# Batched four-layer graph attention network with normalisation and residual sums

A Trainium2 kernel in Tile, and a series of changes to it. Each change is traced through the code, then its result is given.

The kernel takes each batch's `x` tile through four graph-attention layers in SBUF and adds every layer's output to that tile; the inputs have N = H = 512, F = 256 and NH = 4, so `NT` is 4, `KF` is 2 and `TP` is 2. TensorE transposes and multiplies into the PSUM tags `tr`, `mm` and `av`; ScalarE and VectorE evacuate PSUM and compute the softmax, and GpSimd adds the masks. Two Python generators, one for even and one for odd batches, are advanced in turn from yield to yield, the first one 40 yields ahead, and this fixes the order in which the code writes its instructions. The semaphores follow from reads and writes of tiles. The tiles of one tag share `bufs` slots, and a slot returns when its tile's last access is done.

## The inputs

The reference program's inputs, by name, type and shape:

~~~text
x: float32 [32, 512, 256]
adj: int32 [512, 512]
L0_gnn_W: float32 [256, 256]
L0_gnn_a: float32 [512, 1]
L1_gnn_W: float32 [256, 256]
L1_gnn_a: float32 [512, 1]
L2_gnn_W: float32 [256, 256]
L2_gnn_a: float32 [4, 128]
L3_gnn_mlp1_w: float32 [256, 512]
L3_gnn_mlp1_b: float32 [512]
L3_gnn_mlp2_w: float32 [512, 256]
L3_gnn_mlp2_b: float32 [256]
L3_gnn_W_fc: float32 [512, 512]
L3_gnn_a_fc: float32 [1024, 1]
L3_gnn_W_hand: float32 [256, 256]
L3_gnn_a_hand: float32 [512, 1]
~~~

## The kernel

This version passes the check below.

~~~python
from contextlib import ExitStack
import concourse.bass as bass
import concourse.tile as tile
from concourse import mybir
from concourse.masks import make_identity
from concourse._compat import with_exitstack
FP = mybir.dt.float32
BF = mybir.dt.bfloat16
I32 = mybir.dt.int32
AF = mybir.ActivationFunctionType
OP = mybir.AluOpType
AX = mybir.AxisListType
NEG = -1.0e30
EPS = 1.0e-5
LEAD = 40
@with_exitstack
def kernel_body(
    ctx: ExitStack,
    tc: tile.TileContext,
    x: bass.AP,
    adj: bass.AP,
    w0: bass.AP,
    a0: bass.AP,
    w1: bass.AP,
    a1: bass.AP,
    w2: bass.AP,
    a2: bass.AP,
    mlp1_w: bass.AP,
    mlp1_b: bass.AP,
    mlp2_w: bass.AP,
    mlp2_b: bass.AP,
    w_fc: bass.AP,
    a_fc: bass.AP,
    w_hand: bass.AP,
    a_hand: bass.AP,
    out: bass.AP,
):
    nc = tc.nc
    B, N, F = x.shape
    P = 128
    NT = N // P
    KF = F // P
    H = mlp1_w.shape[1]
    KH = H // P
    NH = a2.shape[0]
    D = F // NH
    const = ctx.enter_context(tc.tile_pool(name="const", bufs=1))
    work = ctx.enter_context(tc.tile_pool(name="work", bufs=2))
    psum = ctx.enter_context(tc.tile_pool(name="psum", bufs=1, space=bass.MemoryType.PSUM))
    def bank_tr():
        return psum.tile([P, NT, P], FP, tag="tr", name="tr", bufs=3)
    def bank_mm():
        return psum.tile([P, N], FP, tag="mm", name="mm", bufs=2)
    def bank_av():
        return psum.tile([P, N], FP, tag="av", name="av", bufs=3)
    ident = const.tile([P, P], FP, name="ident")
    make_identity(nc, ident)
    neg_half = const.tile([P, NT], FP, name="neg_half")
    nc.vector.memset(neg_half, -0.5)
    minus1 = const.tile([P, 1], FP, name="minus1")
    nc.vector.memset(minus1, -1.0)
    def load_x(b):
        t = work.tile([P, NT, F], FP, tag="x", name="x", bufs=4)
        nc.sync.dma_start(t, x[b].rearrange("(t p) f -> p t f", p=P))
        return t
    xts = {0: load_x(0), 1: load_x(1)}
    adj_sb = work.tile([P, NT, N], I32, tag="u", name="adj", bufs=3)
    nc.sync.dma_start(adj_sb, adj.rearrange("(t p) j -> p t j", p=P))
    m_pos = const.tile([P, NT, N], BF, name="m_pos")
    nc.vector.tensor_scalar(m_pos, adj_sb, 0.0, NEG, op0=OP.is_le, op1=OP.mult)
    m_nz = const.tile([P, NT, N], BF, name="m_nz")
    nc.vector.tensor_scalar(m_nz, adj_sb, 0.0, NEG, op0=OP.is_equal, op1=OP.mult)
    m_self = const.tile([P, NT, N], BF, name="m_self")
    nc.gpsimd.affine_select(
        out=m_self, in_=m_pos, pattern=[[P, NT], [-1, N]], base=0, channel_multiplier=1,
        compare_op=OP.not_equal, fill=0.0,
    )
    row_nz = const.tile([P, NT], FP, name="row_nz")
    nc.vector.tensor_reduce(row_nz, m_nz, AX.X, OP.max)
    nc.vector.tensor_scalar(row_nz, row_nz, -0.5, None, op0=OP.is_gt)
    def load_w(w, name, extra):
        kt, cols = w.shape[0] // P, w.shape[1]
        t = const.tile([P, kt, cols + extra], FP, name=name)
        nc.sync.dma_start(t[:, :, :cols], w.rearrange("(k p) f -> p k f", p=P))
        return t
    def project(dst, wt, a_cols, cols):
        kt, ft, n = wt.shape[1], cols // P, dst.shape[2]
        for k in range(kt):
            p = bank_tr()
            for f in range(ft):
                nc.tensor.transpose(p[:, f, :], wt[:, k, f * P:(f + 1) * P], ident)
            wT = work.tile([P, NT, P], FP, tag="e", name="wT", bufs=4)
            nc.scalar.copy(wT[:, :ft, :], p[:, :ft, :])
            q = bank_mm()
            for f in range(ft):
                nc.tensor.matmul(q[:, :n], wT[:, f, :], a_cols[:, f, :], start=(f == 0), stop=(f == ft - 1))
            nc.vector.tensor_copy(dst[:, k, :], q[:, :n])
    def load_a(a, name):
        ft = a.shape[0] // (2 * P)
        t = const.tile([P, ft, 2], FP, name=name)
        for s in range(2):
            nc.sync.dma_start(
                t[:, :, s:s + 1],
                a[s * ft * P:(s + 1) * ft * P, :].rearrange("(t p) o -> p t o", p=P),
            )
        return t
    W0 = load_w(w0, "W0", 2)
    project(W0[:, :, F:], W0, load_a(a0, "A0"), F)
    W1 = load_w(w1, "W1", 2)
    project(W1[:, :, F:], W1, load_a(a1, "A1"), F)
    W2 = load_w(w2, "W2", 2 * NH)
    A2 = const.tile([P, KF, 2 * NH], FP, name="A2")
    nc.vector.memset(A2, 0.0)
    for h in range(NH):
        t, r = divmod(h * D, P)
        for s in range(2):
            nc.sync.dma_start(
                A2[r:r + D, t, s * NH + h:s * NH + h + 1],
                a2[h:h + 1, s * D:(s + 1) * D].rearrange("o d -> d o"),
            )
    project(W2[:, :, F:], W2, A2, F)
    WM1 = load_w(mlp1_w, "WM1", 0)
    WFC = load_w(w_fc, "WFC", 2)
    project(WFC[:, :, H:], WFC, load_a(a_fc, "AFC"), H)
    WM2 = load_w(mlp2_w, "WM2", 0)
    WHA = load_w(w_hand, "WHA", 2)
    project(WHA[:, :, F:], WHA, load_a(a_hand, "AHA"), F)
    b1 = const.tile([P, KH], FP, name="b1")
    b2 = const.tile([P, KF], FP, name="b2")
    with nc.allow_non_contiguous_dma(reason="bias vectors onto partitions"):
        nc.sync.dma_start(b1, mlp1_b.rearrange("(t p) -> p t", p=P))
        nc.sync.dma_start(b2, mlp2_b.rearrange("(t p) -> p t", p=P))
    def small(shape, name):
        return work.tile([P] + shape, FP, tag=name, name=name, bufs=4)
    def norm_t(xt):
        st = small([NT, 6], "st")
        mv = small([NT, 2], "mv")
        for t in range(NT):
            nc.vector.bn_stats(st[:, t, :], xt[:, t, :])
            nc.vector.bn_aggr(mv[:, t, :], st[:, t, :])
        ve = small([NT], "ve")
        nc.gpsimd.tensor_scalar_add(ve, mv[:, :, 1], EPS)
        rs = small([NT], "rs")
        nc.gpsimd.tensor_tensor(rs, ve, neg_half, OP.pow)
        yield
        xn = work.tile([P, NT, F], FP, tag="xn", name="xn")
        for t in range(NT):
            nc.vector.tensor_scalar(
                xn[:, t, :], xt[:, t, :], mv[:, t, 0:1], rs[:, t:t + 1], op0=OP.subtract, op1=OP.mult
            )
        hT = work.tile([P, KF, N], FP, tag="hT", name="hT")
        for k in range(KF):
            p = bank_tr()
            for t in range(NT):
                nc.tensor.transpose(p[:, t, :], xn[:, t, k * P:(k + 1) * P], ident)
            nc.scalar.activation(hT[:, k, :], p.rearrange("p t i -> p (t i)"), AF.Relu)
        yield
        return hT
    def linear(inT, w, cols):
        kt = inT.shape[1]
        hs = work.tile([P, NT, cols], FP, tag="hs", name="hs")
        for t in range(NT):
            n = min(cols, N)
            p = bank_mm()
            for k in range(kt):
                nc.tensor.matmul(
                    p[:, :n], inT[:, k, t * P:(t + 1) * P], w[:, k, :n], start=(k == 0), stop=(k == kt - 1)
                )
            if t % 2 == 0:
                nc.scalar.copy(hs[:, t, :n], p[:, :n])
            else:
                nc.vector.tensor_copy(hs[:, t, :n], p[:, :n])
            yield
        if cols > N:
            r = cols - N
            p = bank_mm()
            for t in range(NT):
                for k in range(kt):
                    nc.tensor.matmul(
                        p[:, t * r:(t + 1) * r], inT[:, k, t * P:(t + 1) * P], w[:, k, N:],
                        start=(k == 0), stop=(k == kt - 1),
                    )
            nc.vector.tensor_copy(hs[:, :, N:], p[:, :NT * r].rearrange("p (t r) -> p t r", r=r))
        return hs
    def linear_t(inT, w, bias, name):
        kt, ft = inT.shape[1], w.shape[2] // P
        o = work.tile([P, ft, N], FP, tag=name, name=name, bufs=2)
        for f in range(ft):
            p = bank_mm()
            for k in range(kt):
                nc.tensor.matmul(p, w[:, k, f * P:(f + 1) * P], inT[:, k, :], start=(k == 0), stop=(k == kt - 1))
            nc.scalar.activation(o[:, f, :], p, AF.Relu, bias=bias[:, f:f + 1])
            yield
        return o
    def attention(hs, i_col, j_col, alpha, mask):
        s_i = hs[:, :, i_col]
        p = bank_tr()
        for t in range(NT):
            nc.tensor.transpose(p[:, t, :], hs[:, t, j_col:j_col + 1].to_broadcast([P, P]), ident)
        sj = work.tile([P, N], FP, tag="sj", name="sj", bufs=3)
        nc.scalar.copy(sj, p.rearrange("p t i -> p (t i)"))
        yield
        asi = small([NT], "asi")
        nc.vector.tensor_scalar_mul(asi, s_i, alpha)
        nz = small([NT], "nz")
        nm = small([NT], "nm")
        if mask is None:
            mx = small([1], "mx1")
            nc.vector.tensor_reduce(mx, sj, AX.X, OP.max)
            nc.vector.tensor_scalar(nz, s_i, mx, -1.0, op0=OP.add, op1=OP.mult)
            rows = [sj] * NT
        else:
            u = work.tile([P, NT, N], FP, tag="u", name="u", bufs=3)
            for t in range(NT):
                nc.gpsimd.tensor_add(u[:, t, :], sj, mask[:, t, :])
            mx = small([NT], "mx")
            nc.vector.tensor_reduce(mx, u, AX.X, OP.max)
            nc.vector.scalar_tensor_tensor(nz, mx, -1.0, s_i, op0=OP.mult, op1=OP.subtract)
            rows = [u[:, t, :] for t in range(NT)]
        nc.vector.scalar_tensor_tensor(nm, nz, alpha, nz, op0=OP.mult, op1=OP.min)
        yield
        w = work.tile([P, NT, N], FP, tag="w", name="w")
        den = small([NT], "den")
        for t in range(NT):
            e = work.tile([P, N], FP, tag="e", name="e", bufs=4)
            nc.scalar.activation(e, rows[t], AF.Identity, bias=asi[:, t:t + 1], scale=alpha)
            nc.vector.scalar_tensor_tensor(e, rows[t], hs[:, t, i_col:i_col + 1], e, op0=OP.add, op1=OP.max)
            nc.scalar.activation(w[:, t, :], e, AF.Exp, bias=nm[:, t:t + 1], accum_out=den[:, t:t + 1])
            if t % 2:
                yield
        rden = small([NT], "rden")
        nc.vector.reciprocal(rden, den)
        wT = work.tile([P, NT, N], FP, tag="wT", name="wT")
        for j in range(NT):
            p = bank_tr()
            for t in range(NT):
                nc.tensor.transpose(p[:, t, :], w[:, t, j * P:(j + 1) * P], ident)
            src = p.rearrange("p t i -> p (t i)")
            if j % 2 == 0:
                nc.vector.tensor_copy(wT[:, j, :], src)
            else:
                nc.scalar.copy(wT[:, j, :], src)
            if j % 2:
                yield
        return wT, rden
    def aggregate(p, wT, hs, t, c0, c1):
        for j in range(NT):
            nc.tensor.matmul(
                p, wT[:, j, t * P:(t + 1) * P], hs[:, j, c0:c1], start=(j == 0), stop=(j == NT - 1)
            )
    def ytile():
        return work.tile([P, N], FP, tag="y", name="y", bufs=8)
    def etile():
        return work.tile([P, N], FP, tag="el", name="el", bufs=4)
    def elu_plus1(y, twice):
        q = etile()
        nc.vector.tensor_scalar_min(q, y, 0.0)
        nc.scalar.activation(q, q, AF.Exp)
        if twice:
            nc.scalar.activation(q, q, AF.Exp, bias=minus1)
        nc.vector.scalar_tensor_tensor(y, y, 0.0, q, op0=OP.max, op1=OP.add)
    TP = N // F
    def averages(wT, rden, hs, t0):
        p = bank_av()
        for i in range(TP):
            aggregate(p[:, i * F:(i + 1) * F], wT, hs, t0 + i, 0, F)
        y = ytile()
        for i in range(TP):
            s = rden[:, t0 + i:t0 + i + 1]
            nc.vector.tensor_scalar_mul(y[:, i * F:(i + 1) * F], p[:, i * F:(i + 1) * F], s)
        return y
    def rows_of(xt, t0):
        return xt[:, t0:t0 + TP, :].rearrange("p t f -> p (t f)")
    def layer0(xt):
        hs = yield from linear((yield from norm_t(xt)), W0, F + 2)
        wT, rden = yield from attention(hs, F, F + 1, 0.2, m_self)
        for t0 in range(0, NT, TP):
            y = averages(wT, rden, hs, t0)
            elu_plus1(y, False)
            xr = rows_of(xt, t0)
            nc.vector.scalar_tensor_tensor(xr, y, -1.0, xr, op0=OP.add, op1=OP.add)
            yield
    def layer1(xt):
        hs = yield from linear((yield from norm_t(xt)), W1, F + 2)
        wT, rden = yield from attention(hs, F, F + 1, 0.01, m_nz)
        for t0 in range(0, NT, TP):
            y = averages(wT, rden, hs, t0)
            xr = rows_of(xt, t0)
            nc.vector.scalar_tensor_tensor(xr, y, 0.0, xr, op0=OP.max, op1=OP.add)
            yield
    def layer2(xt):
        hs = yield from linear((yield from norm_t(xt)), W2, F + 2 * NH)
        ys = [ytile() for _ in range(0, NT, TP)]
        for h in range(NH):
            wT, rden = yield from attention(hs, F + h, F + NH + h, 0.2, m_nz)
            rz = small([NT], "rz")
            nc.vector.tensor_mul(rz, rden, row_nz)
            p = bank_av()
            for t in range(NT):
                aggregate(p[:, t * D:(t + 1) * D], wT, hs, t, h * D, (h + 1) * D)
            for i, y in enumerate(ys):
                t0 = i * TP
                nc.vector.tensor_mul(
                    y.rearrange("p (t f) -> p t f", f=F)[:, :, h * D:(h + 1) * D],
                    p[:, t0 * D:(t0 + TP) * D].rearrange("p (t d) -> p t d", d=D),
                    rz[:, t0:t0 + TP].unsqueeze(2).to_broadcast([P, TP, D]),
                )
            yield
        for i, y in enumerate(ys):
            elu_plus1(y, False)
            xr = rows_of(xt, i * TP)
            nc.vector.scalar_tensor_tensor(xr, y, -1.0, xr, op0=OP.add, op1=OP.add)
            yield
    def layer3(xt):
        oT = yield from linear_t((yield from norm_t(xt)), WM1, b1, "oT")
        hs = yield from linear(oT, WFC, H + 2)
        wT, rden = yield from attention(hs, H, H + 1, 0.2, None)
        ys = []
        for t in range(NT):
            p = bank_av()
            aggregate(p, wT, hs, t, 0, H)
            y = ytile()
            nc.vector.tensor_scalar_mul(y, p, rden[:, t:t + 1])
            elu_plus1(y, True)
            ys.append(y)
            yield
        for f in range(KH):
            p = bank_tr()
            for t in range(NT):
                nc.tensor.transpose(p[:, t, :], ys[t][:, f * P:(f + 1) * P], ident)
            nc.vector.scalar_tensor_tensor(
                oT[:, f, :], p.rearrange("p t i -> p (t i)"), -1.0, oT[:, f, :], op0=OP.add, op1=OP.add
            )
        yield
        rT = yield from linear_t(oT, WM2, b2, "rT")
        hs = yield from linear(rT, WHA, F + 2)
        wT, rden = yield from attention(hs, F, F + 1, 0.2, m_pos)
        for t0 in range(0, NT, TP):
            y = averages(wT, rden, hs, t0)
            elu_plus1(y, True)
            p = bank_tr()
            pf = p.rearrange("p t i -> p (t i)")
            for i in range(TP):
                for k in range(KF):
                    nc.tensor.transpose(
                        p[:, i * KF + k, :], rT[:, k, (t0 + i) * P:(t0 + i + 1) * P], ident
                    )
            nc.vector.scalar_tensor_tensor(y, pf, -1.0, y, op0=OP.add, op1=OP.add)
            xr = rows_of(xt, t0)
            nc.vector.scalar_tensor_tensor(xr, y, 0.0, xr, op0=OP.max, op1=OP.add)
            yield
    def batch(b):
        xt = xts.pop(b)
        if b + 2 < B:
            xts[b + 2] = load_x(b + 2)
        for layer in (layer0, layer1, layer2, layer3):
            yield from layer(xt)
        nc.sync.dma_start(out[b].rearrange("(t p) f -> p t f", p=P), xt)
    def stream(first):
        for b in range(first, B, 2):
            yield from batch(b)
    lead, trail = stream(0), stream(1)
    for _ in range(LEAD):
        next(lead)
    live = [lead, trail]
    while live:
        for g in list(live):
            if next(g, live) is live:
                live.remove(g)
_INS = [
    "x", "adj", "L0_gnn_W", "L0_gnn_a", "L1_gnn_W", "L1_gnn_a", "L2_gnn_W", "L2_gnn_a",
    "L3_gnn_mlp1_w", "L3_gnn_mlp1_b", "L3_gnn_mlp2_w", "L3_gnn_mlp2_b",
    "L3_gnn_W_fc", "L3_gnn_a_fc", "L3_gnn_W_hand", "L3_gnn_a_hand",
]
def kernel(**inputs):
    import numpy as _np
    import concourse.bacc as _bacc
    from concourse.bass_utils import run_bass_kernel_spmd as _run
    nc = _bacc.Bacc("TRN2", target_bir_lowering=False, num_devices=1)
    arrays, args = {}, []
    for name in _INS:
        a = _np.ascontiguousarray(inputs[name])
        arrays[f"in_{name}_dram"] = a
        args.append(
            nc.dram_tensor(f"in_{name}_dram", a.shape, mybir.dt.from_np(a.dtype), kind="ExternalInput").ap()
        )
    args.append(nc.dram_tensor("out_0_dram", arrays["in_x_dram"].shape, FP, kind="ExternalOutput").ap())
    with tile.TileContext(nc) as tc:
        kernel_body(tc, *args)
    r = _run(nc, [arrays], core_ids=[0])
    return r.results[0]["out_0_dram"]
~~~

## The check

Each version is built for the chip and then run in the instruction-level simulator with its race detector on. The run must end, and the outputs must be finite and agree with the reference within bounds. A version can fail by a data race (a PSUM bank conflict among them), a semaphore race, a deadlock, NaN or inf, wrong values, a read of memory that it has not written, or a refusal by the build. The simulator fills memory that was never written with NaN and refuses most reads of bytes that still belong to an earlier tile. Tile gives a tile its slot at its first write; tiles of one tag take their slots in the order in which the code first writes them, while other ready work may be reordered; a deadlock over slots is found when the kernel is built.

## Change 1, to the kernel above

~~~diff
--- before.py
+++ after.py
@@ -12,7 +12,8 @@
 AX = mybir.AxisListType
 NEG = -1.0e30
 EPS = 1.0e-5
-LEAD = 40
+NS = 3
+LEAD = 22
 @with_exitstack
 def kernel_body(
     ctx: ExitStack,
@@ -63,8 +64,8 @@
         t = work.tile([P, NT, F], FP, tag="x", name="x", bufs=4)
         nc.sync.dma_start(t, x[b].rearrange("(t p) f -> p t f", p=P))
         return t
-    xts = {0: load_x(0), 1: load_x(1)}
-    adj_sb = work.tile([P, NT, N], I32, tag="u", name="adj", bufs=3)
+    xts = {b: load_x(b) for b in range(NS)}
+    adj_sb = work.tile([P, NT, N], I32, tag="u", name="adj", bufs=2)
     nc.sync.dma_start(adj_sb, adj.rearrange("(t p) j -> p t j", p=P))
     m_pos = const.tile([P, NT, N], BF, name="m_pos")
     nc.vector.tensor_scalar(m_pos, adj_sb, 0.0, NEG, op0=OP.is_le, op1=OP.mult)
@@ -158,7 +159,7 @@
         return hT
     def linear(inT, w, cols):
         kt = inT.shape[1]
-        hs = work.tile([P, NT, cols], FP, tag="hs", name="hs")
+        hs = work.tile([P, NT, cols], FP, tag="hs", name="hs", bufs=3)
         for t in range(NT):
             n = min(cols, N)
             p = bank_mm()
@@ -192,7 +193,7 @@
             nc.scalar.activation(o[:, f, :], p, AF.Relu, bias=bias[:, f:f + 1])
             yield
         return o
-    def attention(hs, i_col, j_col, alpha, mask):
+    def logits(hs, i_col, j_col, alpha, mask):
         s_i = hs[:, :, i_col]
         p = bank_tr()
         for t in range(NT):
@@ -210,7 +211,7 @@
             nc.vector.tensor_scalar(nz, s_i, mx, -1.0, op0=OP.add, op1=OP.mult)
             rows = [sj] * NT
         else:
-            u = work.tile([P, NT, N], FP, tag="u", name="u", bufs=3)
+            u = work.tile([P, NT, N], FP, tag="u", name="u", bufs=2)
             for t in range(NT):
                 nc.gpsimd.tensor_add(u[:, t, :], sj, mask[:, t, :])
             mx = small([NT], "mx")
@@ -219,6 +220,8 @@
             rows = [u[:, t, :] for t in range(NT)]
         nc.vector.scalar_tensor_tensor(nm, nz, alpha, nz, op0=OP.mult, op1=OP.min)
         yield
+        return rows, asi, nm
+    def weights(hs, i_col, alpha, rows, asi, nm):
         w = work.tile([P, NT, N], FP, tag="w", name="w")
         den = small([NT], "den")
         for t in range(NT):
@@ -243,6 +246,9 @@
             if j % 2:
                 yield
         return wT, rden
+    def attention(hs, i_col, j_col, alpha, mask):
+        lg = yield from logits(hs, i_col, j_col, alpha, mask)
+        return (yield from weights(hs, i_col, alpha, *lg))
     def aggregate(p, wT, hs, t, c0, c1):
         for j in range(NT):
             nc.tensor.matmul(
@@ -291,8 +297,12 @@
     def layer2(xt):
         hs = yield from linear((yield from norm_t(xt)), W2, F + 2 * NH)
         ys = [ytile() for _ in range(0, NT, TP)]
+        ahead = yield from logits(hs, F, F + NH, 0.2, m_nz)
         for h in range(NH):
-            wT, rden = yield from attention(hs, F + h, F + NH + h, 0.2, m_nz)
+            lg = ahead
+            if h + 1 < NH:
+                ahead = yield from logits(hs, F + h + 1, F + NH + h + 1, 0.2, m_nz)
+            wT, rden = yield from weights(hs, F + h, 0.2, *lg)
             rz = small([NT], "rz")
             nc.vector.tensor_mul(rz, rden, row_nz)
             p = bank_av()
@@ -351,18 +361,21 @@
             yield
     def batch(b):
         xt = xts.pop(b)
-        if b + 2 < B:
-            xts[b + 2] = load_x(b + 2)
+        if b + NS < B:
+            xts[b + NS] = load_x(b + NS)
         for layer in (layer0, layer1, layer2, layer3):
             yield from layer(xt)
         nc.sync.dma_start(out[b].rearrange("(t p) f -> p t f", p=P), xt)
     def stream(first):
-        for b in range(first, B, 2):
+        for b in range(first, B, NS):
             yield from batch(b)
-    lead, trail = stream(0), stream(1)
-    for _ in range(LEAD):
-        next(lead)
-    live = [lead, trail]
+    live = []
+    for i in range(NS):
+        live.append(stream(i))
+        if i + 1 < NS:
+            for _ in range(LEAD):
+                for g in live:
+                    next(g)
     while live:
         for g in list(live):
             if next(g, live) is live:
~~~

The change interleaves three streams set apart by `LEAD` rounds, splits `attention` into `logits` and `weights`, computes each `layer2` head's logits one head ahead, and sets `u` to two buffers and `hs` to three. Two things are to be checked: whether two `u` slots suffice for every order in which three streams hold and request them, and whether each `x` prefetch gets one of four slots without a circular wait.

`layer2` codes `logits` of head h+1 before `weights` of head h, so a stream holds two `u` tiles until `weights` has read its last row block. `layer0` and `layer1` take 14 advances each, which puts head 3's `u` in stream 0's advance 52 and the `e` tiles of head 2's `weights` in 53 and 54, two in each. Stream 2 runs 2 × 22 = 44 advances behind. Its `layer0` writes `u` in its advance 8, the same round as 52 but after stream 0.

Heads 2 and 3 of stream 0 then fill both `u` slots, and stream 2's `u` waits. Head 2's slot comes free only after advance 54. The `e` tiles of 54 follow, in code order, those of stream 2's advance 9, which read the missing `u`. So `u` waits for `e`, and `e` waits for `u`. Unreleased `asi` tiles pile up behind this.

The first three `x` tiles and batch 3's prefetch fill four slots. Batch 4's load waits for batch 0's store, which needs no later `x`. That is no circle of its own, but batch 0 has stopped, so the store never comes.

Verdict: it deadlocks.

Result: the version deadlocked.

~~~text
DeadlockException: Deadlock detected!
Tile x_483 (needed by I-484, InstDMACopy from kernel.py::65) is waiting for a slot of tag 'x' (without tag= or offset=, a tile's tag is its name) of pool 'work' (bufs=4); all of that tag's slots are held by x_254, x_73, x_75, x_77.
Tile u_1191 (needed by I-1192, InstTensorTensor from kernel.py::216) is waiting for a slot of tag 'u' (without tag= or offset=, a tile's tag is its name) of pool 'work' (bufs=2); all of that tag's slots are held by u_1160, u_931.
Tile asi_1438 (needed by I-1439, InstTensorScalarPtr from kernel.py::205) is waiting for a slot of tag 'asi' (without tag= or offset=, a tile's tag is its name) of pool 'work' (bufs=4); all of that tag's slots are held by asi_1156, asi_1187, asi_1364, asi_927.
[cut]
~~~

## Change 2, to the kernel above

~~~diff
--- before.py
+++ after.py
@@ -10,9 +10,10 @@
 AF = mybir.ActivationFunctionType
 OP = mybir.AluOpType
 AX = mybir.AxisListType
-NEG = -1.0e30
+NEG = -(2.0 ** 100)
 EPS = 1.0e-5
-LEAD = 40
+NS = 3
+LEAD = 27
 @with_exitstack
 def kernel_body(
     ctx: ExitStack,
@@ -48,7 +49,7 @@
     work = ctx.enter_context(tc.tile_pool(name="work", bufs=2))
     psum = ctx.enter_context(tc.tile_pool(name="psum", bufs=1, space=bass.MemoryType.PSUM))
     def bank_tr():
-        return psum.tile([P, NT, P], FP, tag="tr", name="tr", bufs=3)
+        return psum.tile([P, NT, P], FP, tag="tr", name="tr", bufs=4)
     def bank_mm():
         return psum.tile([P, N], FP, tag="mm", name="mm", bufs=2)
     def bank_av():
@@ -158,7 +159,7 @@
         return hT
     def linear(inT, w, cols):
         kt = inT.shape[1]
-        hs = work.tile([P, NT, cols], FP, tag="hs", name="hs")
+        hs = work.tile([P, NT, cols], FP, tag="hs", name="hs", bufs=NS)
         for t in range(NT):
             n = min(cols, N)
             p = bank_mm()
@@ -192,7 +193,7 @@
             nc.scalar.activation(o[:, f, :], p, AF.Relu, bias=bias[:, f:f + 1])
             yield
         return o
-    def attention(hs, i_col, j_col, alpha, mask):
+    def logits(hs, i_col, j_col, alpha, mask):
         s_i = hs[:, :, i_col]
         p = bank_tr()
         for t in range(NT):
@@ -209,8 +210,9 @@
             nc.vector.tensor_reduce(mx, sj, AX.X, OP.max)
             nc.vector.tensor_scalar(nz, s_i, mx, -1.0, op0=OP.add, op1=OP.mult)
             rows = [sj] * NT
+            u = work.tile([P, NT, N], FP, tag="u", name="w", bufs=4)
         else:
-            u = work.tile([P, NT, N], FP, tag="u", name="u", bufs=3)
+            u = work.tile([P, NT, N], FP, tag="u", name="u", bufs=4)
             for t in range(NT):
                 nc.gpsimd.tensor_add(u[:, t, :], sj, mask[:, t, :])
             mx = small([NT], "mx")
@@ -219,7 +221,8 @@
             rows = [u[:, t, :] for t in range(NT)]
         nc.vector.scalar_tensor_tensor(nm, nz, alpha, nz, op0=OP.mult, op1=OP.min)
         yield
-        w = work.tile([P, NT, N], FP, tag="w", name="w")
+        return rows, u, asi, nm
+    def weights(hs, i_col, alpha, rows, w, asi, nm):
         den = small([NT], "den")
         for t in range(NT):
             e = work.tile([P, N], FP, tag="e", name="e", bufs=4)
@@ -243,6 +246,9 @@
             if j % 2:
                 yield
         return wT, rden
+    def attention(hs, i_col, j_col, alpha, mask):
+        lg = yield from logits(hs, i_col, j_col, alpha, mask)
+        return (yield from weights(hs, i_col, alpha, *lg))
     def aggregate(p, wT, hs, t, c0, c1):
         for j in range(NT):
             nc.tensor.matmul(
@@ -251,7 +257,7 @@
     def ytile():
         return work.tile([P, N], FP, tag="y", name="y", bufs=8)
     def etile():
-        return work.tile([P, N], FP, tag="el", name="el", bufs=4)
+        return work.tile([P, N], FP, tag="el", name="el", bufs=3)
     def elu_plus1(y, twice):
         q = etile()
         nc.vector.tensor_scalar_min(q, y, 0.0)
@@ -291,8 +297,12 @@
     def layer2(xt):
         hs = yield from linear((yield from norm_t(xt)), W2, F + 2 * NH)
         ys = [ytile() for _ in range(0, NT, TP)]
+        ahead = yield from logits(hs, F, F + NH, 0.2, m_nz)
         for h in range(NH):
-            wT, rden = yield from attention(hs, F + h, F + NH + h, 0.2, m_nz)
+            lg = ahead
+            if h + 1 < NH:
+                ahead = yield from logits(hs, F + h + 1, F + NH + h + 1, 0.2, m_nz)
+            wT, rden = yield from weights(hs, F + h, 0.2, *lg)
             rz = small([NT], "rz")
             nc.vector.tensor_mul(rz, rden, row_nz)
             p = bank_av()
@@ -351,18 +361,21 @@
             yield
     def batch(b):
         xt = xts.pop(b)
-        if b + 2 < B:
-            xts[b + 2] = load_x(b + 2)
         for layer in (layer0, layer1, layer2, layer3):
+            if layer is layer3 and b + NS < B:
+                xts[b + NS] = load_x(b + NS)
             yield from layer(xt)
         nc.sync.dma_start(out[b].rearrange("(t p) f -> p t f", p=P), xt)
     def stream(first):
-        for b in range(first, B, 2):
+        for b in range(first, B, NS):
             yield from batch(b)
-    lead, trail = stream(0), stream(1)
-    for _ in range(LEAD):
-        next(lead)
-    live = [lead, trail]
+    live = []
+    for i in range(NS):
+        live.append(stream(i))
+        if i + 1 < NS:
+            for _ in range(LEAD):
+                for g in live:
+                    next(g)
     while live:
         for g in list(live):
             if next(g, live) is live:
~~~

The change runs three streams, computes `layer2` logits a head ahead, stores softmax weights in the `u` tile, moves the `x` prefetch to `layer3`, and alters `NEG`, `LEAD` and several buffer counts. Two things are to be checked: whether `xts` holds an entry for every batch that `batch` pops, and whether the `tr`, `mm` and `av` tiles together fit the eight PSUM banks.

`xts` starts as `{0: load_x(0), 1: load_x(1)}`, and `batch(b)` adds only `xts[b + NS]`. With `NS = 3` no line adds key 2, yet `stream(2)` opens with `batch(2)` and `xts.pop(b)`. That lookup fails, but only when the third generator is first advanced, after two blocks of 27 rounds.

`bank_tr` asks for four slots, `bank_mm` for two and `bank_av` for three. Each tile holds 512 fp32 per partition, one 2 KiB bank, so nine banks are wanted of eight. This is a fault too, but space is laid out only once the body has been traced.

A third place is met before both. Setup declares `adj_sb` with `tag="u"` and `bufs=3`. `logits` declares `tag="u"` with `bufs=4`. One tag is one set of slots and cannot have two counts. Stream 0, still running alone, reaches `u = work.tile([P, NT, N], FP, tag="u", name="u", bufs=4)` in its eighth advance, inside `layer0` with `m_self`, and the build refuses the kernel at that call.

Verdict: the build refuses it.

Result: the version was refused by the build.

~~~text
AssertionError: In a pool, same tags must have the same bufs, align_bytes and offset, but bufs 4 != 3 or align_bytes 32 != 32 or offset None != None for u
  line 367, in batch: yield from layer(xt)
  line 282, in layer0: wT, rden = yield from attention(hs, F, F + 1, 0.2, m_self)
  line 250, in attention: lg = yield from logits(hs, i_col, j_col, alpha, mask)
  line 215, in logits: u = work.tile([P, NT, N], FP, tag="u", name="u", bufs=4)
~~~

## Change 3, to the kernel above

~~~diff
--- before.py
+++ after.py
@@ -12,7 +12,8 @@
 AX = mybir.AxisListType
 NEG = -1.0e30
 EPS = 1.0e-5
-LEAD = 40
+NS = 3
+LEAD = 22
 @with_exitstack
 def kernel_body(
     ctx: ExitStack,
@@ -63,8 +64,8 @@
         t = work.tile([P, NT, F], FP, tag="x", name="x", bufs=4)
         nc.sync.dma_start(t, x[b].rearrange("(t p) f -> p t f", p=P))
         return t
-    xts = {0: load_x(0), 1: load_x(1)}
-    adj_sb = work.tile([P, NT, N], I32, tag="u", name="adj", bufs=3)
+    xts = {b: load_x(b) for b in range(NS)}
+    adj_sb = work.tile([P, NT, N], I32, tag="u", name="adj", bufs=2)
     nc.sync.dma_start(adj_sb, adj.rearrange("(t p) j -> p t j", p=P))
     m_pos = const.tile([P, NT, N], BF, name="m_pos")
     nc.vector.tensor_scalar(m_pos, adj_sb, 0.0, NEG, op0=OP.is_le, op1=OP.mult)
@@ -158,7 +159,7 @@
         return hT
     def linear(inT, w, cols):
         kt = inT.shape[1]
-        hs = work.tile([P, NT, cols], FP, tag="hs", name="hs")
+        hs = work.tile([P, NT, cols], FP, tag="hs", name="hs", bufs=3)
         for t in range(NT):
             n = min(cols, N)
             p = bank_mm()
@@ -192,7 +193,7 @@
             nc.scalar.activation(o[:, f, :], p, AF.Relu, bias=bias[:, f:f + 1])
             yield
         return o
-    def attention(hs, i_col, j_col, alpha, mask):
+    def logits(hs, i_col, j_col, alpha, mask):
         s_i = hs[:, :, i_col]
         p = bank_tr()
         for t in range(NT):
@@ -210,7 +211,7 @@
             nc.vector.tensor_scalar(nz, s_i, mx, -1.0, op0=OP.add, op1=OP.mult)
             rows = [sj] * NT
         else:
-            u = work.tile([P, NT, N], FP, tag="u", name="u", bufs=3)
+            u = work.tile([P, NT, N], FP, tag="u", name="u", bufs=2)
             for t in range(NT):
                 nc.gpsimd.tensor_add(u[:, t, :], sj, mask[:, t, :])
             mx = small([NT], "mx")
@@ -219,6 +220,8 @@
             rows = [u[:, t, :] for t in range(NT)]
         nc.vector.scalar_tensor_tensor(nm, nz, alpha, nz, op0=OP.mult, op1=OP.min)
         yield
+        return rows, asi, nm
+    def weights(hs, i_col, alpha, rows, asi, nm):
         w = work.tile([P, NT, N], FP, tag="w", name="w")
         den = small([NT], "den")
         for t in range(NT):
@@ -243,6 +246,9 @@
             if j % 2:
                 yield
         return wT, rden
+    def attention(hs, i_col, j_col, alpha, mask):
+        lg = yield from logits(hs, i_col, j_col, alpha, mask)
+        return (yield from weights(hs, i_col, alpha, *lg))
     def aggregate(p, wT, hs, t, c0, c1):
         for j in range(NT):
             nc.tensor.matmul(
@@ -251,7 +257,7 @@
     def ytile():
         return work.tile([P, N], FP, tag="y", name="y", bufs=8)
     def etile():
-        return work.tile([P, N], FP, tag="el", name="el", bufs=4)
+        return work.tile([P, N], FP, tag="el", name="el", bufs=3)
     def elu_plus1(y, twice):
         q = etile()
         nc.vector.tensor_scalar_min(q, y, 0.0)
@@ -291,8 +297,12 @@
     def layer2(xt):
         hs = yield from linear((yield from norm_t(xt)), W2, F + 2 * NH)
         ys = [ytile() for _ in range(0, NT, TP)]
+        ahead = yield from logits(hs, F, F + NH, 0.2, m_nz)
         for h in range(NH):
-            wT, rden = yield from attention(hs, F + h, F + NH + h, 0.2, m_nz)
+            lg = ahead
+            if h + 1 < NH:
+                ahead = yield from logits(hs, F + h + 1, F + NH + h + 1, 0.2, m_nz)
+            wT, rden = yield from weights(hs, F + h, 0.2, *lg)
             rz = small([NT], "rz")
             nc.vector.tensor_mul(rz, rden, row_nz)
             p = bank_av()
@@ -351,18 +361,21 @@
             yield
     def batch(b):
         xt = xts.pop(b)
-        if b + 2 < B:
-            xts[b + 2] = load_x(b + 2)
         for layer in (layer0, layer1, layer2, layer3):
+            if layer is layer3 and b + NS < B:
+                xts[b + NS] = load_x(b + NS)
             yield from layer(xt)
         nc.sync.dma_start(out[b].rearrange("(t p) f -> p t f", p=P), xt)
     def stream(first):
-        for b in range(first, B, 2):
+        for b in range(first, B, NS):
             yield from batch(b)
-    lead, trail = stream(0), stream(1)
-    for _ in range(LEAD):
-        next(lead)
-    live = [lead, trail]
+    live = []
+    for i in range(NS):
+        live.append(stream(i))
+        if i + 1 < NS:
+            for _ in range(LEAD):
+                for g in live:
+                    next(g)
     while live:
         for g in list(live):
             if next(g, live) is live:
~~~

The change runs three streams, computes each `layer2` head's logits one head ahead, prefetches `x` at `layer3`, and sets `u` to two buffers, `hs` to three and `el` to three. Two things are to be checked: whether every `x` tile is in `xts` before `batch` pops it, and whether two `u` slots suffice for every order in which three streams hold and request them.

Keys 0, 1 and 2 are loaded by `xts = {b: load_x(b) for b in range(NS)}`. `batch(b)` sets `xts[b + NS]` on entering `layer3`, and the same generator pops that key only after the batch has ended. Every pop finds its entry. The four `x` slots go to batches 0 to 3; batch 4's load waits for batch 0's store, which depends on no later `x` tile.

A batch reaches `layer2` after 14 + 14 advances. There stream 0 writes head 2's `u` in advance 45 and head 3's in 52, and `weights` of head 2 reads its `u` in 53 and 54, with two `e` tiles in each. Stream 2, 44 advances behind, requests `u` for `layer0` in round 52, after stream 0. Both slots are taken, and head 2's returns only after 54.

In round 53 stream 2's `weights` codes its first two `e` tiles, computed from the `u` it lacks. Tag `e` is first written in code order, so stream 0's `e` tiles of round 54 stay behind them. Head 2's `u` is never released. `asi` fills behind it, and batch 0's store never frees an `x` slot.

Verdict: it deadlocks.

Result: the version deadlocked.

~~~text
DeadlockException: Deadlock detected!
Tile x_2303 (needed by I-2304, InstDMACopy from kernel.py::65) is waiting for a slot of tag 'x' (without tag= or offset=, a tile's tag is its name) of pool 'work' (bufs=4); all of that tag's slots are held by x_1568, x_73, x_75, x_77.
Tile u_1185 (needed by I-1186, InstTensorTensor from kernel.py::216) is waiting for a slot of tag 'u' (without tag= or offset=, a tile's tag is its name) of pool 'work' (bufs=2); all of that tag's slots are held by u_1154, u_927.
Tile asi_1432 (needed by I-1433, InstTensorScalarPtr from kernel.py::205) is waiting for a slot of tag 'asi' (without tag= or offset=, a tile's tag is its name) of pool 'work' (bufs=4); all of that tag's slots are held by asi_1150, asi_1181, asi_1358, asi_923.
[cut]
~~~

## Change 4, to the kernel above

This one passes the check and is taken as given; a later change starts from it.

~~~diff
--- before.py
+++ after.py
@@ -10,9 +10,10 @@
 AF = mybir.ActivationFunctionType
 OP = mybir.AluOpType
 AX = mybir.AxisListType
-NEG = -1.0e30
+NEG = -(2.0 ** 100)
 EPS = 1.0e-5
-LEAD = 40
+NS = 3
+LEAD = 27
 @with_exitstack
 def kernel_body(
     ctx: ExitStack,
~~~

## Change 5, on top of change 4

This one passes the check and is taken as given; a later change starts from it.

~~~diff
--- before.py
+++ after.py
@@ -49,11 +49,11 @@
     work = ctx.enter_context(tc.tile_pool(name="work", bufs=2))
     psum = ctx.enter_context(tc.tile_pool(name="psum", bufs=1, space=bass.MemoryType.PSUM))
     def bank_tr():
-        return psum.tile([P, NT, P], FP, tag="tr", name="tr", bufs=3)
+        return psum.tile([P, NT, P], FP, tag="tr", name="tr", bufs=4)
     def bank_mm():
         return psum.tile([P, N], FP, tag="mm", name="mm", bufs=2)
     def bank_av():
-        return psum.tile([P, N], FP, tag="av", name="av", bufs=3)
+        return psum.tile([P, N], FP, tag="av", name="av", bufs=2)
     ident = const.tile([P, P], FP, name="ident")
     make_identity(nc, ident)
     neg_half = const.tile([P, NT], FP, name="neg_half")
@@ -61,11 +61,11 @@
     minus1 = const.tile([P, 1], FP, name="minus1")
     nc.vector.memset(minus1, -1.0)
     def load_x(b):
-        t = work.tile([P, NT, F], FP, tag="x", name="x", bufs=4)
+        t = work.tile([P, NT, F], FP, tag="x", name="x", bufs=5)
         nc.sync.dma_start(t, x[b].rearrange("(t p) f -> p t f", p=P))
         return t
-    xts = {0: load_x(0), 1: load_x(1)}
-    adj_sb = work.tile([P, NT, N], I32, tag="u", name="adj", bufs=3)
+    xts = {b: load_x(b) for b in range(NS)}
+    adj_sb = work.tile([P, NT, N], I32, tag="u", name="adj", bufs=4)
     nc.sync.dma_start(adj_sb, adj.rearrange("(t p) j -> p t j", p=P))
     m_pos = const.tile([P, NT, N], BF, name="m_pos")
     nc.vector.tensor_scalar(m_pos, adj_sb, 0.0, NEG, op0=OP.is_le, op1=OP.mult)
@@ -159,7 +159,7 @@
         return hT
     def linear(inT, w, cols):
         kt = inT.shape[1]
-        hs = work.tile([P, NT, cols], FP, tag="hs", name="hs")
+        hs = work.tile([P, NT, cols], FP, tag="hs", name="hs", bufs=NS)
         for t in range(NT):
             n = min(cols, N)
             p = bank_mm()
@@ -193,7 +193,7 @@
             nc.scalar.activation(o[:, f, :], p, AF.Relu, bias=bias[:, f:f + 1])
             yield
         return o
-    def attention(hs, i_col, j_col, alpha, mask):
+    def logits(hs, i_col, j_col, alpha, mask):
         s_i = hs[:, :, i_col]
         p = bank_tr()
         for t in range(NT):
@@ -210,8 +210,9 @@
             nc.vector.tensor_reduce(mx, sj, AX.X, OP.max)
             nc.vector.tensor_scalar(nz, s_i, mx, -1.0, op0=OP.add, op1=OP.mult)
             rows = [sj] * NT
+            u = work.tile([P, NT, N], FP, tag="u", name="w", bufs=4)
         else:
-            u = work.tile([P, NT, N], FP, tag="u", name="u", bufs=3)
+            u = work.tile([P, NT, N], FP, tag="u", name="u", bufs=4)
             for t in range(NT):
                 nc.gpsimd.tensor_add(u[:, t, :], sj, mask[:, t, :])
             mx = small([NT], "mx")
@@ -220,7 +221,8 @@
             rows = [u[:, t, :] for t in range(NT)]
         nc.vector.scalar_tensor_tensor(nm, nz, alpha, nz, op0=OP.mult, op1=OP.min)
         yield
-        w = work.tile([P, NT, N], FP, tag="w", name="w")
+        return rows, u, asi, nm
+    def weights(hs, i_col, alpha, rows, w, asi, nm):
         den = small([NT], "den")
         for t in range(NT):
             e = work.tile([P, N], FP, tag="e", name="e", bufs=4)
@@ -244,6 +246,9 @@
             if j % 2:
                 yield
         return wT, rden
+    def attention(hs, i_col, j_col, alpha, mask):
+        lg = yield from logits(hs, i_col, j_col, alpha, mask)
+        return (yield from weights(hs, i_col, alpha, *lg))
     def aggregate(p, wT, hs, t, c0, c1):
         for j in range(NT):
             nc.tensor.matmul(
@@ -252,7 +257,7 @@
     def ytile():
         return work.tile([P, N], FP, tag="y", name="y", bufs=8)
     def etile():
-        return work.tile([P, N], FP, tag="el", name="el", bufs=4)
+        return work.tile([P, N], FP, tag="el", name="el", bufs=3)
     def elu_plus1(y, twice):
         q = etile()
         nc.vector.tensor_scalar_min(q, y, 0.0)
@@ -292,8 +297,12 @@
     def layer2(xt):
         hs = yield from linear((yield from norm_t(xt)), W2, F + 2 * NH)
         ys = [ytile() for _ in range(0, NT, TP)]
+        ahead = yield from logits(hs, F, F + NH, 0.2, m_nz)
         for h in range(NH):
-            wT, rden = yield from attention(hs, F + h, F + NH + h, 0.2, m_nz)
+            lg = ahead
+            if h + 1 < NH:
+                ahead = yield from logits(hs, F + h + 1, F + NH + h + 1, 0.2, m_nz)
+            wT, rden = yield from weights(hs, F + h, 0.2, *lg)
             rz = small([NT], "rz")
             nc.vector.tensor_mul(rz, rden, row_nz)
             p = bank_av()
@@ -352,18 +361,21 @@
             yield
     def batch(b):
         xt = xts.pop(b)
-        if b + 2 < B:
-            xts[b + 2] = load_x(b + 2)
         for layer in (layer0, layer1, layer2, layer3):
+            if layer is layer3 and b + NS < B:
+                xts[b + NS] = load_x(b + NS)
             yield from layer(xt)
         nc.sync.dma_start(out[b].rearrange("(t p) f -> p t f", p=P), xt)
     def stream(first):
-        for b in range(first, B, 2):
+        for b in range(first, B, NS):
             yield from batch(b)
-    lead, trail = stream(0), stream(1)
-    for _ in range(LEAD):
-        next(lead)
-    live = [lead, trail]
+    live = []
+    for i in range(NS):
+        live.append(stream(i))
+        if i + 1 < NS:
+            for _ in range(LEAD):
+                for g in live:
+                    next(g)
     while live:
         for g in list(live):
             if next(g, live) is live:
~~~

## Change 6, to the kernel above

~~~diff
--- before.py
+++ after.py
@@ -48,7 +48,7 @@
     work = ctx.enter_context(tc.tile_pool(name="work", bufs=2))
     psum = ctx.enter_context(tc.tile_pool(name="psum", bufs=1, space=bass.MemoryType.PSUM))
     def bank_tr():
-        return psum.tile([P, NT, P], FP, tag="tr", name="tr", bufs=3)
+        return psum.tile([P, NT, P], FP, tag="tr", name="tr", bufs=4)
     def bank_mm():
         return psum.tile([P, N], FP, tag="mm", name="mm", bufs=2)
     def bank_av():
~~~

The change raises the buffer count of the PSUM tag `tr` from three to four and leaves `mm` at two and `av` at three. Two things are to be checked: whether the slots of `tr`, `mm` and `av` together fit the eight PSUM banks, and whether each `tr` tile is fully read before its slot goes to a later tile.

`bank_tr` makes `[P, NT, P]` tiles and the other two helpers make `[P, N]` tiles. Both shapes hold 512 fp32 values per partition, 2,048 bytes, which is one whole bank. Tags do not share slots: the pool keeps `bufs` slots for each tag, and it is opened once through `ctx.enter_context` and stays open to the end of the body. The request is 4 + 2 + 3 = 9 banks. The Trainium skill's page "PSUM — Partial Sum Buffer" gives 8 banks of 2 KiB per partition, and the old counts 3 + 2 + 3 already used them all. The ninth slot has no place.

Each `tr` tile is filled by transposes and then read, before the next yield, by one instruction such as `nc.scalar.copy(sj, p.rearrange("p t i -> p (t i)"))`. A later tile gets the slot only after that read, so reuse is in order with three slots or four.

The second place therefore holds, but it does not help: however few `tr` tiles are live at once, all four slots are reserved. The `psum` pool cannot be laid out, and the build refuses the kernel.

Verdict: the build refuses it.

Result: the version was refused by the build.

~~~text
ValueError: Not enough space for pool "psum" with 18 kb per partition, max_allocated=0 in MemoryType.PSUM. There was 8 banks left
  Pool allocated at kernel.py:49
  line 389, in kernel: kernel_body(tc, *args)
~~~

## Change 7, on top of change 5

~~~diff
--- before.py
+++ after.py
@@ -10,10 +10,10 @@
 AF = mybir.ActivationFunctionType
 OP = mybir.AluOpType
 AX = mybir.AxisListType
-NEG = -(2.0 ** 100)
+NEG = -1.0e30
 EPS = 1.0e-5
 NS = 3
-LEAD = 27
+LEAD = 22
 @with_exitstack
 def kernel_body(
     ctx: ExitStack,
@@ -49,11 +49,11 @@
     work = ctx.enter_context(tc.tile_pool(name="work", bufs=2))
     psum = ctx.enter_context(tc.tile_pool(name="psum", bufs=1, space=bass.MemoryType.PSUM))
     def bank_tr():
-        return psum.tile([P, NT, P], FP, tag="tr", name="tr", bufs=4)
+        return psum.tile([P, NT, P], FP, tag="tr", name="tr", bufs=3)
     def bank_mm():
         return psum.tile([P, N], FP, tag="mm", name="mm", bufs=2)
     def bank_av():
-        return psum.tile([P, N], FP, tag="av", name="av", bufs=2)
+        return psum.tile([P, N], FP, tag="av", name="av", bufs=3)
     ident = const.tile([P, P], FP, name="ident")
     make_identity(nc, ident)
     neg_half = const.tile([P, NT], FP, name="neg_half")
@@ -61,11 +61,11 @@
     minus1 = const.tile([P, 1], FP, name="minus1")
     nc.vector.memset(minus1, -1.0)
     def load_x(b):
-        t = work.tile([P, NT, F], FP, tag="x", name="x", bufs=5)
+        t = work.tile([P, NT, F], FP, tag="x", name="x", bufs=4)
         nc.sync.dma_start(t, x[b].rearrange("(t p) f -> p t f", p=P))
         return t
     xts = {b: load_x(b) for b in range(NS)}
-    adj_sb = work.tile([P, NT, N], I32, tag="u", name="adj", bufs=4)
+    adj_sb = work.tile([P, NT, N], I32, tag="u", name="adj", bufs=2)
     nc.sync.dma_start(adj_sb, adj.rearrange("(t p) j -> p t j", p=P))
     m_pos = const.tile([P, NT, N], BF, name="m_pos")
     nc.vector.tensor_scalar(m_pos, adj_sb, 0.0, NEG, op0=OP.is_le, op1=OP.mult)
@@ -159,7 +159,7 @@
         return hT
     def linear(inT, w, cols):
         kt = inT.shape[1]
-        hs = work.tile([P, NT, cols], FP, tag="hs", name="hs", bufs=NS)
+        hs = work.tile([P, NT, cols], FP, tag="hs", name="hs", bufs=3)
         for t in range(NT):
             n = min(cols, N)
             p = bank_mm()
@@ -257,7 +257,7 @@
     def ytile():
         return work.tile([P, N], FP, tag="y", name="y", bufs=8)
     def etile():
-        return work.tile([P, N], FP, tag="el", name="el", bufs=3)
+        return work.tile([P, N], FP, tag="el", name="el", bufs=4)
     def elu_plus1(y, twice):
         q = etile()
         nc.vector.tensor_scalar_min(q, y, 0.0)
@@ -361,9 +361,9 @@
             yield
     def batch(b):
         xt = xts.pop(b)
+        if b + NS < B:
+            xts[b + NS] = load_x(b + NS)
         for layer in (layer0, layer1, layer2, layer3):
-            if layer is layer3 and b + NS < B:
-                xts[b + NS] = load_x(b + NS)
             yield from layer(xt)
         nc.sync.dma_start(out[b].rearrange("(t p) f -> p t f", p=P), xt)
     def stream(first):
~~~

The change restores `NEG`, sets `LEAD` to 22, returns `tr`, `av`, `x` and `el` to earlier counts, allocates `adj` with two buffers, and moves the `x` prefetch to the start of `batch`. Two things are to be checked: whether `adj` and the tiles from `logits` declare one consistent buffer count for tag `u`, and whether four `x` slots admit the earlier prefetch across three streams.

`adj_sb` is declared in setup under `tag="u"`, now with `bufs=2`. The two `u = work.tile(...)` lines in `logits` are untouched by the diff and still pass `bufs=4`, both under `tag="u"`. A tag is one set of slots, so its calls must give one count, and 2 is not 4. Stream 0 meets the disagreement in its eighth advance: two advances of `norm_t`, four of `linear`, one for `sj`, then the `u` call in `layer0` with `m_self`. It is still running alone, inside the first 22 rounds.

For `x`, batches 0 to 2 and the prefetch of batch 3 take the four slots. From then on the tile of batch b waits for the store of batch b - 4. Only batch b reads that tile, and the code reaches batch b after that store. The store itself needs no later `x` tile, so the earlier prefetch waits without closing a circle.

The second place is therefore no fault. The first is, and it is met while the instructions are being written, before any slot is assigned: the build refuses the kernel at the `u` call.

Verdict: the build refuses it.

Result: the version was refused by the build.

~~~text
AssertionError: In a pool, same tags must have the same bufs, align_bytes and offset, but bufs 4 != 2 or align_bytes 32 != 32 or offset None != None for u
  line 367, in batch: yield from layer(xt)
  line 282, in layer0: wT, rden = yield from attention(hs, F, F + 1, 0.2, m_self)
  line 250, in attention: lg = yield from logits(hs, i_col, j_col, alpha, mask)
  line 215, in logits: u = work.tile([P, NT, N], FP, tag="u", name="u", bufs=4)
~~~
